# A change to a kernel

A Trainium2 kernel in Tile. Each change is traced through the code before it is run; then its result is given, and at the end why.

## The inputs

The reference program's inputs, by name, type and shape:

~~~text
x: float32 [16, 256, 32, 32]
L0_conv_w_proj: float32 [256, 768]
L0_conv_b_proj: float32 [768]
L0_conv_w_out: float32 [256, 256]
L0_conv_b_out: float32 [256]
L1_conv_gn1_w: float32 [256]
L1_conv_gn1_b: float32 [256]
L1_conv_gn2_w: float32 [256]
L1_conv_gn2_b: float32 [256]
L1_conv_qkv_w: float32 [768, 256]
L1_conv_proj_w: float32 [256, 256]
L1_conv_proj_b: float32 [256]
L1_conv_phys_bias: float32 [1, 8, 1, 1]
L1_conv_mlp_w1: float32 [1024, 256]
L1_conv_mlp_b1: float32 [1024]
L1_conv_mlp_w2: float32 [256, 1024]
L1_conv_mlp_b2: float32 [256]
~~~

## The kernel

This version passes the check below.

~~~python
from contextlib import ExitStack
import concourse.bass as bass
import concourse.tile as tile
from concourse import mybir
from concourse.masks import make_identity
from concourse._compat import with_exitstack
F32 = mybir.dt.float32
I32 = mybir.dt.int32
AF = mybir.ActivationFunctionType
ALU = mybir.AluOpType
AX = mybir.AxisListType
P = 128
GROUPS = 32
EPS = 1e-5
HEADS0, D0 = 4, 64
HEADS1, D1 = 8, 32
TB = 512
DEN_MAX = 1e25
DEN_MIN = 1e-20
class Later:
    def __init__(self):
        self.queue = []
    def after(self, steps, fn):
        self.queue.append([steps, fn])
    def tick(self):
        due = []
        for q in self.queue:
            q[0] -= 1
        due = [q for q in self.queue if q[0] <= 0]
        self.queue = [q for q in self.queue if q[0] > 0]
        for _, fn in due:
            fn()
    def flush(self):
        while self.queue:
            self.tick()
@with_exitstack
def kernel_body(
    ctx: ExitStack,
    tc: tile.TileContext,
    x: bass.AP,
    w_proj: bass.AP,
    b_proj: bass.AP,
    w_out: bass.AP,
    b_out: bass.AP,
    gn1_w: bass.AP,
    gn1_b: bass.AP,
    gn2_w: bass.AP,
    gn2_b: bass.AP,
    qkv_wT: bass.AP,
    proj_wT: bass.AP,
    proj_b: bass.AP,
    phys_bias: bass.AP,
    mlp_w1T: bass.AP,
    mlp_b1: bass.AP,
    mlp_w2T: bass.AP,
    mlp_b2: bass.AP,
    out: bass.AP,
):
    nc = tc.nc
    B, C, S = x.shape
    HID = mlp_w1T.shape[1]
    CC = C // P
    SB = S // P
    NT = S // TB
    HC = HID // P
    GSZ = C // GROUPS
    const = ctx.enter_context(tc.tile_pool(name="const", bufs=1))
    wp = const.tile([P, CC, 3, HEADS0, D0], F32, name="wp")
    for t in (1, 0, 2):
        for cc in range(CC):
            nc.scalar.dma_start(
                wp[:, cc, t],
                w_proj[cc * P : (cc + 1) * P, :].rearrange(
                    "p (h t d) -> p t h d", t=3, d=D0
                )[:, t],
            )
    bp = b_proj.rearrange("(g i t d) -> i t d g", i=2, t=3, d=D0)
    bqk = const.tile([P, 2, HEADS0 // 2], F32, name="bqk")
    for i in range(2):
        for t in range(2):
            nc.gpsimd.dma_start(bqk[i * D0 : (i + 1) * D0, t, :], bp[i, t])
    bv = const.tile([P, HEADS0, D0], F32, name="bv")
    nc.gpsimd.dma_start(
        bv,
        b_proj.rearrange("(h t d) -> t h d", t=3, d=D0)[2].partition_broadcast(P),
    )
    pb = const.tile([P, HEADS1], F32, name="pb")
    nc.gpsimd.dma_start(pb, phys_bias.partition_broadcast(P))
    def load_vec(v, n, name):
        t = const.tile([P, n], F32, name=name)
        nc.gpsimd.dma_start(t, v.rearrange("(c p) -> p c", p=P))
        return t
    bo = load_vec(b_out, CC, "bo")
    g1w = load_vec(gn1_w, CC, "g1w")
    g1b = load_vec(gn1_b, CC, "g1b")
    g2w = load_vec(gn2_w, CC, "g2w")
    g2b = load_vec(gn2_b, CC, "g2b")
    pjb = load_vec(proj_b, CC, "pjb")
    m1b = load_vec(mlp_b1, HC, "m1b")
    m2b = load_vec(mlp_b2, CC, "m2b")
    def load_mat(w, name):
        k, n = w.shape
        t = const.tile([P, k // P, n], F32, name=name)
        nc.scalar.dma_start(t, w.rearrange("(c p) n -> p c n", p=P))
        return t
    wo = load_mat(w_out, "wo")
    wq = load_mat(qkv_wT, "wq")
    wpj = load_mat(proj_wT, "wpj")
    w1 = load_mat(mlp_w1T, "w1")
    w2 = load_mat(mlp_w2T, "w2")
    ident = const.tile([P, P], F32, name="ident")
    make_identity(nc, ident)
    gind = const.tile([P, P // GSZ], F32, name="gind")
    nc.vector.tensor_reduce(
        gind, ident.rearrange("p (g j) -> p g j", j=GSZ), AX.X, ALU.add
    )
    gavg = const.tile([P, P // GSZ, GSZ], F32, name="gavg")
    nc.vector.tensor_scalar(
        gavg,
        gind.unsqueeze(2).to_broadcast([P, P // GSZ, GSZ]),
        1.0 / GSZ,
        None,
        ALU.mult,
    )
    gavg = gavg.rearrange("p g j -> p (g j)")
    mhalf = const.tile([P, CC], F32, name="mhalf")
    nc.gpsimd.memset(mhalf, -0.5)
    ones = const.tile([P, D0], F32, name="ones")
    nc.gpsimd.memset(ones, 1.0)
    ebias = const.tile([P, HEADS1], F32, name="ebias")
    nc.scalar.activation(ebias, pb, AF.Exp)
    eones = const.tile([P, HEADS1, D1], F32, name="eones")
    nc.vector.tensor_copy(eones, ebias.unsqueeze(2).to_broadcast([P, HEADS1, D1]))
    in_range = const.tile([P, 1], I32, name="in_range")
    with ExitStack() as first:
        first_pass(
            first, tc, x, out,
            dict(
                wp=wp, bqk=bqk, bv=bv, pb=pb, bo=bo, g1w=g1w, g1b=g1b, g2w=g2w,
                g2b=g2b, pjb=pjb, m1b=m1b, m2b=m2b, wo=wo, wq=wq, wpj=wpj, w1=w1,
                w2=w2, ident=ident, gavg=gavg, mhalf=mhalf, ones=ones, eones=eones,
                in_range=in_range,
            ),
        )
    good = nc.values_load(in_range[0:1, 0:1], min_val=0, max_val=1)
    with tc.If(good == 0):
        with ExitStack() as again:
            general_pass(
                again, tc, x, out,
                dict(
                    wp=wp, bqk=bqk, bv=bv, pb=pb, bo=bo, g1w=g1w, g1b=g1b, g2w=g2w,
                    g2b=g2b, pjb=pjb, m1b=m1b, m2b=m2b, wo=wo, wq=wq, wpj=wpj, w1=w1,
                    w2=w2, ident=ident, gavg=gavg, mhalf=mhalf,
                ),
            )
def first_pass(ctx, tc, x, out, k):
    nc = tc.nc
    B, C, S = x.shape
    CC, SB, NT = C // P, S // P, S // TB
    HC = k["w1"].shape[2] // P
    later = Later()
    act = ctx.enter_context(tc.tile_pool(name="act", bufs=1))
    work = ctx.enter_context(tc.tile_pool(name="work", bufs=2))
    small = ctx.enter_context(tc.tile_pool(name="small", bufs=2))
    ps_s = ctx.enter_context(
        tc.tile_pool(name="ps_s", bufs=3, space=bass.MemoryType.PSUM)
    )
    ps_a = ctx.enter_context(
        tc.tile_pool(name="ps_a", bufs=2, space=bass.MemoryType.PSUM)
    )
    def wide(name):
        return ps_s.tile([P, 2, TB], F32, tag="s", name=name)
    def bank(name):
        return ps_a.tile([P, TB], F32, tag="acc", name=name)
    blocks = 2 * B * NT * CC
    dsum = act.tile([P, blocks], F32, name="dsum")
    lsum = act.tile([P, blocks], F32, name="lsum")
    block = iter(range(blocks))
    def load_x(b):
        t = act.tile([P, CC, S], F32, tag="x", name=f"x_{b}", bufs=3)
        for cc in range(CC):
            nc.sync.dma_start(t[:, cc, :], x[b, cc * P : (cc + 1) * P, :])
        return t
    cols = [P]
    def product(o, w, r, **flags):
        for c0 in range(0, P, cols[0]):
            sl = slice(c0, c0 + cols[0])
            nc.tensor.matmul(o[sl], w[:, sl], r, **flags)
    def attention(layer, b, D, qT, kT, v_of, ones_of, scale, project):
        key = f"{layer}_{b}"
        G = P // D
        items = [(t, c) for t in range(NT) for c in range(CC)]
        units = [(i, kb) for i in range(len(items)) for kb in range(SB)]
        per = 6 // G
        steps = [units[n : n + per] for n in range(0, len(units), per)]
        res = act.tile([P, CC, S], F32, tag="res", name=f"res_{key}")
        accs, held, sums = {}, {}, {}
        def scores(i, kb):
            t, c = items[i]
            tiles = [wide(f"s_{key}_{i}_{kb}_{n}") for n in range(G // 2)]
            for g in range(G):
                nc.tensor.matmul(
                    tiles[g // 2][:, g % 2, :],
                    kT[g * D : (g + 1) * D, c, kb * P : (kb + 1) * P],
                    qT[g * D : (g + 1) * D, c, t * TB : (t + 1) * TB],
                    start=True,
                    stop=True,
                )
            es = []
            for n, s in enumerate(tiles):
                e = work.tile(
                    [P, 2, TB], F32, tag="e", name=f"e_{key}_{i}_{kb}_{n}", bufs=8
                )
                nc.scalar.activation(e, s, AF.Exp, scale=scale)
                es.append(e)
            return i, kb, es
        def weigh(i, kb, es):
            t, c = items[i]
            if kb == 0:
                accs[i] = bank(f"acc_{key}_{i}")
            for g in range(G):
                nc.tensor.matmul(
                    accs[i][g * D : (g + 1) * D, :],
                    v_of(c * G + g, kb),
                    es[g // 2][:, g % 2, :],
                    start=(kb == 0),
                    stop=(kb == SB - 1),
                )
            if kb == 0:
                held[i] = es
                return
            if kb == 1:
                sums[i] = [
                    work.tile([P, 2, TB], F32, tag="es", name=f"es_{key}_{i}_{n}", bufs=4)
                    for n in range(G // 2)
                ]
            for n, e in enumerate(es):
                d = sums[i][n]
                nc.vector.tensor_add(d, held[i][n] if kb == 1 else d, e)
            if kb == SB - 1:
                r = res[:, c, t * TB : (t + 1) * TB]
                nc.scalar.copy(r, accs.pop(i))
                later.after(2, lambda: normalise(i, r))
        def normalise(i, r):
            t, c = items[i]
            den = bank(f"den_{key}_{i}")
            for g in range(G):
                nc.tensor.matmul(
                    den[g * D : (g + 1) * D, :],
                    ones_of(c * G + g),
                    sums[i][g // 2][:, g % 2, :],
                    start=True,
                    stop=True,
                )
            at = next(block)
            d = work.tile([P, TB], F32, tag="d", name=f"d_{key}_{i}", bufs=1)
            nc.scalar.activation(
                d, den, AF.Identity, accum_out=dsum[:, at : at + 1]
            )
            nc.scalar.activation(
                den, den, AF.Exp, scale=-1.0 / DEN_MIN, accum_out=lsum[:, at : at + 1]
            )
            nc.vector.reciprocal(d, d)
            nc.vector.tensor_mul(r, r, d)
            if c == CC - 1:
                later.after(3, lambda: project(t, res))
        cols[0] = D
        pending = []
        for step in steps:
            now = [scores(*u) for u in step]
            for p in pending:
                weigh(*p)
            pending = now
            yield
        for p in pending:
            weigh(*p)
        yield
        cols[0] = P
    def out_proj(key, w, nk, src, bias, xs, t, stats):
        ps = wide(f"{key}_{t}")
        for co in range(CC):
            for kc in range(nk):
                product(
                    ps[:, co, :],
                    w[:, kc, co * P : (co + 1) * P],
                    src(kc),
                    start=(kc == 0),
                    stop=(kc == nk - 1),
                )
        for co in range(CC):
            y = xs[:, co, t * TB : (t + 1) * TB]
            nc.vector.scalar_tensor_tensor(
                y, ps[:, co, :], bias[:, co : co + 1], y, ALU.add, ALU.add
            )
            if stats is not None:
                nc.vector.bn_stats(stats[:, co, t, :], y)
    def group_norm(key, src, stats, gw, gb, y):
        st = {}
        def means():
            mv = small.tile([P, CC, 2], F32, tag="mv", name=f"mv_{key}")
            for cc in range(CC):
                nc.vector.bn_aggr(mv[:, cc, :], stats[:, cc].rearrange("p t k -> p (t k)"))
            mean_c = small.tile([P, CC], F32, tag="mean_c", name=f"mean_c_{key}")
            nc.vector.tensor_copy(mean_c, mv[:, :, 0])
            st.update(mv=mv, mean_c=mean_c)
            later.after(1, variances)
        def variances():
            ps = bank(f"gm_{key}")
            product(ps[:, :CC], k["gavg"], st["mean_c"], start=True, stop=True)
            mean = small.tile([P, CC], F32, tag="mean", name=f"mean_{key}")
            nc.vector.tensor_copy(mean, ps[:, :CC])
            dv = small.tile([P, CC], F32, tag="dv", name=f"dv_{key}")
            nc.vector.tensor_sub(dv, st["mean_c"], mean)
            nc.vector.tensor_mul(dv, dv, dv)
            tv = small.tile([P, CC], F32, tag="tv", name=f"tv_{key}")
            nc.vector.tensor_add(tv, dv, st["mv"][:, :, 1])
            st.update(mean=mean, tv=tv)
            later.after(1, apply)
        def apply():
            ps = bank(f"gv_{key}")
            product(ps[:, :CC], k["gavg"], st["tv"], start=True, stop=True)
            rstd = small.tile([P, CC], F32, tag="rstd", name=f"rstd_{key}")
            nc.vector.tensor_scalar(rstd, ps[:, :CC], EPS, None, ALU.add)
            nc.gpsimd.tensor_tensor(rstd, rstd, k["mhalf"], ALU.pow)
            a = small.tile([P, CC], F32, tag="ga", name=f"ga_{key}")
            nc.vector.tensor_mul(a, rstd, gw)
            ma = small.tile([P, CC], F32, tag="gma", name=f"gma_{key}")
            nc.vector.tensor_mul(ma, st["mean"], a)
            c = small.tile([P, CC], F32, tag="gc", name=f"gc_{key}")
            nc.vector.tensor_sub(c, gb, ma)
            for t in range(NT):
                sl = slice(t * TB, (t + 1) * TB)
                for cc in range(CC):
                    nc.vector.tensor_scalar(
                        y[:, cc, sl], src[:, cc, sl],
                        a[:, cc : cc + 1], c[:, cc : cc + 1], ALU.mult, ALU.add,
                    )
        means()
    def qkv(key, D, src, weights, b_qk, b_v, v_op, qT, kT, v_dst):
        def qk(ch, which, dst):
            ps = wide(f"qk_{key}_{ch}_{which}")
            for t in range(NT):
                for cc in range(CC):
                    product(
                        ps[:, t, :],
                        weights(cc, which)[:, ch * P : (ch + 1) * P],
                        src[:, cc, t * TB : (t + 1) * TB],
                        start=(cc == 0),
                        stop=(cc == CC - 1),
                    )
            d = dst[:, ch, :].rearrange("p (t s) -> p t s", t=NT)
            if b_qk is None:
                nc.scalar.copy(d, ps)
            else:
                nc.scalar.activation(
                    d, ps, AF.Identity, bias=b_qk[:, which, ch : ch + 1]
                )
        def v(half):
            ps = wide(f"v_{key}_{half}")
            n = SB // 2
            for i in range(n):
                sb = half * n + i
                o = ps[:, i // 2, (i % 2) * C : (i % 2 + 1) * C]
                for cc in range(CC):
                    product(
                        o,
                        src[:, cc, sb * P : (sb + 1) * P],
                        weights(cc, 2),
                        start=(cc == 0),
                        stop=(cc == CC - 1),
                    )
            H = C // D
            nc.vector.tensor_tensor(
                v_dst[:, half * n : (half + 1) * n],
                ps.rearrange("p a (b h d) -> p (a b) h d", b=2, d=D),
                b_v.unsqueeze(1).to_broadcast([P, n, H, D]),
                v_op,
            )
        pieces = []
        for ch in range(CC):
            pieces.append(lambda ch=ch: qk(ch, 1, kT))
            pieces.append(lambda ch=ch: qk(ch, 0, qT))
        return pieces + [lambda: v(0), lambda: v(1)]
    def qkv_0(b, xb):
        q = act.tile([P, CC, S], F32, tag="q0", name=f"q0_{b}")
        kk = act.tile([P, CC, S], F32, tag="k0", name=f"k0_{b}")
        v = act.tile([P, SB, HEADS0, D0], F32, tag="v0", name=f"v0_{b}")
        return (q, kk, v), qkv(
            f"a{b}", D0, xb,
            lambda cc, which: k["wp"][:, cc, which].rearrange("p h d -> p (h d)"),
            k["bqk"], k["bv"], ALU.add, q, kk, v,
        )
    def qkv_1(b, xn):
        q = act.tile([P, CC, S], F32, tag="q1", name=f"q1_{b}")
        kk = act.tile([P, CC, S], F32, tag="k1", name=f"k1_{b}")
        v = act.tile([P, SB, HEADS1, D1], F32, tag="v1", name=f"v1_{b}")
        return (q, kk, v), qkv(
            f"b{b}", D1, xn,
            lambda cc, which: k["wq"][:, cc, which * C : (which + 1) * C],
            None, k["eones"], ALU.mult, q, kk, v,
        )
    def attention_0(b, qkv_tiles, xb, norm):
        q, kk, v = qkv_tiles
        stats = small.tile([P, CC, NT, 6], F32, tag="st0", name=f"st0_{b}", bufs=2)
        def project(t, res):
            out_proj(
                f"o{b}", k["wo"], CC,
                lambda kc: res[:, kc, t * TB : (t + 1) * TB],
                k["bo"], xb, t, stats,
            )
            if t == NT - 1:
                norm(stats)
        return attention(
            "a", b, D0, q, kk, lambda h, kb: v[:, kb, h], lambda h: k["ones"],
            float(D0) ** -0.5, project,
        )
    def attention_1(b, qkv_tiles, xb, norm):
        q, kk, v = qkv_tiles
        stats = small.tile([P, CC, NT, 6], F32, tag="st1", name=f"st1_{b}", bufs=2)
        def project(t, res):
            out_proj(
                f"j{b}", k["wpj"], CC,
                lambda kc: res[:, kc, t * TB : (t + 1) * TB],
                k["pjb"], xb, t, stats,
            )
            if t == NT - 1:
                norm(stats)
        return attention(
            "b", b, D1, q, kk, lambda h, kb: v[:, kb, h], lambda h: k["eones"][:, h],
            float(D1) ** -0.5, project,
        )
    def mlp(b, xb, hn):
        gs = {}
        def hidden(t, hp):
            ps = wide(f"m1_{b}_{t}_{hp}")
            for n in range(2):
                hc = 2 * hp + n
                for cc in range(CC):
                    nc.tensor.matmul(
                        ps[:, n, :],
                        k["w1"][:, cc, hc * P : (hc + 1) * P],
                        hn[:, cc, t * TB : (t + 1) * TB],
                        start=(cc == 0),
                        stop=(cc == CC - 1),
                    )
                g = work.tile([P, TB], F32, tag="g", name=f"g_{b}_{t}_{hc}", bufs=16)
                nc.scalar.activation(
                    g, ps[:, n, :], AF.Gelu, bias=k["m1b"][:, hc : hc + 1]
                )
                gs[t, hc] = g
        def reduce(t, co, half):
            n = TB // 2
            ps = wide(f"m2_{b}_{t}_{co}_{half}")[:, 0, :n]
            for hc in range(HC):
                product(
                    ps,
                    k["w2"][:, hc, co * P : (co + 1) * P],
                    gs[t, hc][:, half * n : (half + 1) * n],
                    start=(hc == 0),
                    stop=(hc == HC - 1),
                )
            y = xb[:, co, t * TB + half * n : t * TB + (half + 1) * n]
            nc.vector.scalar_tensor_tensor(
                y, ps, k["m2b"][:, co : co + 1], y, ALU.add, ALU.add
            )
            if half:
                nc.sync.dma_start(
                    out[b, co * P : (co + 1) * P, t * TB : (t + 1) * TB],
                    xb[:, co, t * TB : (t + 1) * TB],
                )
        return (
            [lambda t=t, hp=hp: hidden(t, hp) for t in range(NT) for hp in range(HC // 2)],
            [
                lambda t=t, co=co, half=half: reduce(t, co, half)
                for t in range(NT) for co in range(CC) for half in range(2)
            ],
        )
    def run(stage, fill=None):
        for n, _ in enumerate(stage):
            later.tick()
            if fill and n in fill:
                fill[n]()
    def run_pieces(pieces):
        for piece in pieces:
            piece()
            later.tick()
    xs = {0: load_x(0)}
    tiles0, first_qkv = qkv_0(0, xs[0])
    run_pieces(first_qkv)
    hidden, outputs = [], []
    for b in range(B):
        if b + 1 < B:
            xs[b + 1] = load_x(b + 1)
        xn = act.tile([P, CC, S], F32, tag="res", name=f"xn_{b}")
        run(
            attention_0(
                b, tiles0, xs[b],
                lambda st, b=b, xn=xn: group_norm(
                    f"g{b}", xs[b], st, k["g1w"], k["g1b"], xn
                ),
            )
        )
        first_qkv = []
        if b + 1 < B:
            tiles0, first_qkv = qkv_0(b + 1, xs[b + 1])
        run_pieces(first_qkv if b == 0 else hidden)
        later.flush()
        fill = outputs + (first_qkv if b > 0 else [])
        last = NT * CC * SB - 1
        tiles1, second_qkv = qkv_1(b, xn)
        run_pieces(second_qkv)
        hn = act.tile([P, CC, S], F32, tag="gn", name=f"hn_{b}")
        run(
            attention_1(
                b, tiles1, xs[b],
                lambda st, b=b, hn=hn: group_norm(
                    f"h{b}", xs[b], st, k["g2w"], k["g2b"], hn
                ),
            ),
            {n * last // max(len(fill) - 1, 1): piece for n, piece in enumerate(fill)},
        )
        hidden, outputs = mlp(b, xs[b], hn)
    later.flush()
    run_pieces(hidden + outputs)
    ok = small.tile([P, 2], F32, name="ok", bufs=1)
    for j, (what, most) in enumerate(((dsum, DEN_MAX), (lsum, 1e-6))):
        top = small.tile([P, 1], F32, tag="top", name=f"top_{j}")
        nc.vector.tensor_reduce(top, what, AX.X, ALU.add)
        nc.vector.tensor_scalar(ok[:, j : j + 1], top, most, None, ALU.is_le)
    both = small.tile([P, 1], F32, name="both", bufs=1)
    nc.vector.tensor_mul(both, ok[:, 0:1], ok[:, 1:2])
    row = bank("ok_row")
    nc.tensor.transpose(row[0:1, :P], both, k["ident"])
    least = small.tile([P, 1], F32, name="least", bufs=1)
    nc.vector.tensor_reduce(least[0:1], row[0:1, :P], AX.X, ALU.min)
    nc.vector.tensor_copy(k["in_range"][0:1], least[0:1])
def general_pass(ctx, tc, x, out, k):
    nc = tc.nc
    B, C, S = x.shape
    CC, SB, NT, QT = C // P, S // P, S // TB, TB // P
    HC = k["w1"].shape[2] // P
    act = ctx.enter_context(tc.tile_pool(name="g_act", bufs=1))
    work = ctx.enter_context(tc.tile_pool(name="g_work", bufs=2))
    small = ctx.enter_context(tc.tile_pool(name="g_small", bufs=2))
    ps_s = ctx.enter_context(
        tc.tile_pool(name="g_ps_s", bufs=2, space=bass.MemoryType.PSUM)
    )
    ps_m = ctx.enter_context(
        tc.tile_pool(name="g_ps_m", bufs=4, space=bass.MemoryType.PSUM)
    )
    pbs = small.tile([P, HEADS1], F32, name="pbs", bufs=1)
    nc.vector.tensor_scalar(pbs, k["pb"], float(D1) ** 0.5, None, ALU.mult)
    def mm_tile(name):
        return ps_m.tile([P, TB], F32, tag="mm", name=name)
    def attention(key, H, D, qA, kA, vA, scale, bias, resT):
        nb = H // qA.shape[1]
        per = P // D
        for t in range(NT):
            tb = slice(t * TB, (t + 1) * TB)
            for h in range(H):
                lo, sl = (h % nb) * 64, h // nb
                nm = small.tile([P, QT], F32, tag="nm", name=f"nm_{key}_{t}_{h}")
                for j in range(QT):
                    qb = t * QT + j
                    s = ps_s.tile([P, NT, TB], F32, tag="s", name=f"m_{key}_{t}_{h}_{j}")
                    for u in range(NT):
                        nc.tensor.matmul(
                            s[:, u, :],
                            qA[lo : lo + D, sl, qb * P : (qb + 1) * P],
                            kA[lo : lo + D, sl, u * TB : (u + 1) * TB],
                            start=True,
                            stop=True,
                        )
                    nc.vector.tensor_reduce(
                        nm[:, j : j + 1], s, AX.XY, ALU.max, negate=True
                    )
                row = mm_tile(f"row_{key}_{t}_{h}")
                for j in range(QT):
                    nc.tensor.transpose(
                        row[0:1, j * P : (j + 1) * P], nm[:, j : j + 1], k["ident"]
                    )
                d = qA[lo + D : lo + D + 1, sl, tb]
                if bias is None:
                    nc.vector.tensor_copy(d, row[0:1, :])
                else:
                    nc.vector.tensor_scalar(
                        d, row[0:1, :], pbs[0:1, h : h + 1], None, ALU.subtract
                    )
                acc = mm_tile(f"acc_{key}_{t}_{h}")
                for kb in range(SB):
                    s = ps_s.tile([P, NT, TB], F32, tag="s", name=f"w_{key}_{t}_{h}_{kb}")
                    nc.tensor.matmul(
                        s[:, 0, :],
                        kA[lo : lo + D + 1, sl, kb * P : (kb + 1) * P],
                        qA[lo : lo + D + 1, sl, tb],
                        start=True,
                        stop=True,
                    )
                    e = work.tile([P, TB], F32, tag="e", name=f"e_{key}_{t}_{h}_{kb}")
                    nc.scalar.activation(
                        e, s[:, 0, :], AF.Exp, scale=scale,
                        bias=0.0 if bias is None else bias[:, h : h + 1],
                    )
                    nc.tensor.matmul(
                        acc[: 2 * D, :],
                        vA[:, kb, h].rearrange("p o d -> p (o d)"),
                        e,
                        start=(kb == 0),
                        stop=(kb == SB - 1),
                    )
                rden = work.tile([P, TB], F32, tag="rden", name=f"rden_{key}_{t}_{h}")
                nc.vector.reciprocal(rden[:D, :], acc[D : 2 * D, :])
                r0 = (h % per) * D
                nc.vector.tensor_mul(
                    resT[r0 : r0 + D, h // per, tb], acc[:D, :], rden[:D, :]
                )
    def out_proj(key, w, nk, src, bias, xs, t, stats):
        for co in range(CC):
            ps = mm_tile(f"{key}_{t}_{co}")
            for kc in range(nk):
                nc.tensor.matmul(
                    ps,
                    w[:, kc, co * P : (co + 1) * P],
                    src(kc),
                    start=(kc == 0),
                    stop=(kc == nk - 1),
                )
            y = xs[:, co, t * TB : (t + 1) * TB]
            nc.vector.scalar_tensor_tensor(
                y, ps, bias[:, co : co + 1], y, ALU.add, ALU.add
            )
            if stats is not None:
                nc.vector.bn_stats(stats[:, co, t, :], y)
    def group_norm(key, src, stats, gw, gb):
        def tiny(name):
            return small.tile([P, CC], F32, tag=name, name=f"{name}_{key}")
        mv = small.tile([P, CC, 2], F32, tag="mv", name=f"mv_{key}")
        for cc in range(CC):
            nc.vector.bn_aggr(mv[:, cc, :], stats[:, cc].rearrange("p t k -> p (t k)"))
        mean_c, mean, dv, sq, tv = (tiny(n) for n in ("mean_c", "mean", "dv", "sq", "tv"))
        ve, rstd, a, ma, c = (tiny(n) for n in ("ve", "rstd", "a", "ma", "c"))
        nc.vector.tensor_copy(mean_c, mv[:, :, 0])
        ps = mm_tile(f"gm_{key}")
        nc.tensor.matmul(ps[:, :CC], k["gavg"], mean_c, start=True, stop=True)
        nc.vector.tensor_copy(mean, ps[:, :CC])
        nc.vector.tensor_sub(dv, mean_c, mean)
        nc.vector.tensor_mul(sq, dv, dv)
        nc.vector.tensor_add(tv, sq, mv[:, :, 1])
        ps2 = mm_tile(f"gv_{key}")
        nc.tensor.matmul(ps2[:, :CC], k["gavg"], tv, start=True, stop=True)
        nc.vector.tensor_scalar(ve, ps2[:, :CC], EPS, None, ALU.add)
        nc.gpsimd.tensor_tensor(rstd, ve, k["mhalf"], ALU.pow)
        nc.vector.tensor_mul(a, rstd, gw)
        nc.vector.tensor_mul(ma, mean, a)
        nc.vector.tensor_sub(c, gb, ma)
        y = act.tile([P, CC, S], F32, tag="gn", name=f"gn_{key}")
        for cc in range(CC):
            nc.vector.tensor_scalar(
                y[:, cc, :], src[:, cc, :],
                a[:, cc : cc + 1], c[:, cc : cc + 1], ALU.mult, ALU.add,
            )
        return y
    def qkv(key, H, D, src, weights, b_qk, b_v):
        nb, per = (1, 2) if D == 64 else (2, 4)
        qA = act.tile([P, H // nb, S], F32, tag="qA", name=f"qA_{key}")
        kA = act.tile([P, H // nb, S], F32, tag="kA", name=f"kA_{key}")
        vA = act.tile([P, SB, H, 2, D], F32, tag="vA", name=f"vA_{key}")
        for i in range(nb):
            nc.gpsimd.memset(kA[i * 64 + D : i * 64 + D + 1], 1.0)
        nc.gpsimd.memset(vA[:, :, :, 1, :], 1.0)
        for ch in range(CC):
            for which, dst in ((0, qA), (1, kA)):
                for t in range(NT):
                    ps = mm_tile(f"qk_{key}_{ch}_{which}_{t}")
                    for cc in range(CC):
                        nc.tensor.matmul(
                            ps,
                            weights(cc, which)[:, ch * P : (ch + 1) * P],
                            src[:, cc, t * TB : (t + 1) * TB],
                            start=(cc == 0),
                            stop=(cc == CC - 1),
                        )
                    for i in range(per):
                        h = ch * per + i
                        lo = (h % nb) * 64
                        d = dst[lo : lo + D, h // nb, t * TB : (t + 1) * TB]
                        p = ps[i * D : (i + 1) * D, :]
                        if b_qk is None:
                            nc.vector.tensor_copy(d, p)
                        else:
                            bias = b_qk[i * D : (i + 1) * D, which, ch : ch + 1]
                            nc.vector.tensor_scalar(d, p, bias, None, ALU.add)
        for sb in range(SB):
            ps = mm_tile(f"v_{key}_{sb}")
            for cc in range(CC):
                nc.tensor.matmul(
                    ps[:, :C],
                    src[:, cc, sb * P : (sb + 1) * P],
                    weights(cc, 2),
                    start=(cc == 0),
                    stop=(cc == CC - 1),
                )
            psv = ps[:, :C].rearrange("p (h d) -> p h d", d=D)
            if b_v is None:
                nc.vector.tensor_copy(vA[:, sb, :, 0, :], psv)
            else:
                nc.vector.tensor_tensor(vA[:, sb, :, 0, :], psv, b_v, ALU.add)
        return qA, kA, vA
    with tc.For_i(0, B, 1) as b:
        xb = act.tile([P, CC, S], F32, tag="x", name="gx")
        nc.sync.dma_start(
            xb, x[bass.ds(b, 1)].rearrange("o (c p) s -> p (o c) s", p=P)
        )
        res = act.tile([P, CC, S], F32, tag="res", name="gres")
        st = small.tile([P, CC, NT, 6], F32, tag="st", name="gst0")
        attention(
            "ga", HEADS0, D0,
            *qkv(
                "ga", HEADS0, D0, xb,
                lambda cc, which: k["wp"][:, cc, which].rearrange("p h d -> p (h d)"),
                k["bqk"], k["bv"],
            ),
            float(D0) ** -0.5, None, res,
        )
        for t in range(NT):
            out_proj(
                "go", k["wo"], CC, lambda kc: res[:, kc, t * TB : (t + 1) * TB],
                k["bo"], xb, t, st,
            )
        xn = group_norm("gg", xb, st, k["g1w"], k["g1b"])
        res1 = act.tile([P, CC, S], F32, tag="res", name="gres1")
        st1 = small.tile([P, CC, NT, 6], F32, tag="st", name="gst1")
        attention(
            "gb", HEADS1, D1,
            *qkv(
                "gb", HEADS1, D1, xn,
                lambda cc, which: k["wq"][:, cc, which * C : (which + 1) * C],
                None, None,
            ),
            float(D1) ** -0.5, k["pb"], res1,
        )
        for t in range(NT):
            out_proj(
                "gj", k["wpj"], CC, lambda kc: res1[:, kc, t * TB : (t + 1) * TB],
                k["pjb"], xb, t, st1,
            )
        hn = group_norm("gh", xb, st1, k["g2w"], k["g2b"])
        for t in range(NT):
            g = act.tile([P, HC, TB], F32, tag="g", name=f"gg_{t}")
            for hc in range(HC):
                ps = mm_tile(f"gm1_{t}_{hc}")
                for cc in range(CC):
                    nc.tensor.matmul(
                        ps,
                        k["w1"][:, cc, hc * P : (hc + 1) * P],
                        hn[:, cc, t * TB : (t + 1) * TB],
                        start=(cc == 0),
                        stop=(cc == CC - 1),
                    )
                nc.scalar.activation(
                    g[:, hc, :], ps, AF.Gelu, bias=k["m1b"][:, hc : hc + 1]
                )
            out_proj("gm2", k["w2"], HC, lambda kc: g[:, kc, :], k["m2b"], xb, t, None)
        nc.sync.dma_start(
            out[bass.ds(b, 1)].rearrange("o (c p) s -> p (o c) s", p=P), xb
        )
def kernel(**inputs):
    import numpy as _np
    import concourse.bacc as _bacc
    import concourse.tile as _tile
    from concourse import mybir as _mybir
    from concourse.bass_utils import run_bass_kernel_spmd as _run
    x = _np.asarray(inputs["x"])
    B, C, H, W = x.shape
    given = {"x": x.reshape(B, C, H * W)}
    for name in (
        "L0_conv_w_proj", "L0_conv_b_proj", "L0_conv_w_out", "L0_conv_b_out",
        "L1_conv_gn1_w", "L1_conv_gn1_b", "L1_conv_gn2_w", "L1_conv_gn2_b",
        "L1_conv_qkv_w", "L1_conv_proj_w", "L1_conv_proj_b", "L1_conv_phys_bias",
        "L1_conv_mlp_w1", "L1_conv_mlp_b1", "L1_conv_mlp_w2", "L1_conv_mlp_b2",
    ):
        a = _np.asarray(inputs[name])
        if name in ("L1_conv_qkv_w", "L1_conv_proj_w", "L1_conv_mlp_w1", "L1_conv_mlp_w2"):
            a = a.T
        elif name == "L1_conv_phys_bias":
            a = a.reshape(-1)
        given[name] = a
    nc = _bacc.Bacc("TRN2", target_bir_lowering=False, num_devices=1)
    arrays, args = {}, []
    for name, a in given.items():
        a = _np.ascontiguousarray(a)
        arrays[f"in_{name}_dram"] = a
        args.append(nc.dram_tensor(f"in_{name}_dram", a.shape, _mybir.dt.from_np(a.dtype), kind="ExternalInput").ap())
    args.append(nc.dram_tensor("out_0_dram", (B, C, H * W), F32, kind="ExternalOutput").ap())
    with _tile.TileContext(nc) as tc:
        kernel_body(tc, *args)
    r = _run(nc, [arrays], core_ids=[0])
    return r.results[0]["out_0_dram"].reshape(B, C, H, W)
~~~

## The check

Each version is built for the chip and then run in the instruction-level simulator with its race detector on. The run must end, and the outputs must be finite and agree with the reference within bounds. A version can fail by a data race, a semaphore race, a deadlock, NaN or inf, wrong values, a read of memory that it has not written, or a refusal by the build. The simulator fills memory that was never written with NaN and refuses most reads of bytes that still belong to an earlier tile. Tile gives a tile its slot at its first write; tiles of one tag take their slots in the order in which the code first writes them, while other ready work may be reordered; a deadlock over slots is found when the kernel is built. The race detector takes semaphore waits and drains, with what follows from them, as order. Queue order serves between TensorE's matmuls and transposes, except in the row-tile case below; on another engine it does not order a compute instruction's write after an earlier compute instruction's read, whatever the distance. It also counts as data races, when nothing orders them, two engines on one PSUM bank and 32-partition quadrant, reads included; two matmuls from different row tiles of one tiling mode into one bank and quadrant; and two Pool instructions in which different Q7 cores both read or both write the same 16 partitions, the cores being counted from each operand's start partition. A wait on an engine's compute instruction covers its earlier compute instructions. Most reads of SBUF or PSUM bytes last written under another tensor's name are refused, padding included.

## Change 1, to the kernel above

~~~diff
--- before.py
+++ after.py
@@ -190,10 +190,14 @@
         key = f"{layer}_{b}"
         G = P // D
         items = [(t, c) for t in range(NT) for c in range(CC)]
+        if G > 2:
+            items.sort(key=lambda tc: tc[1])
         units = [(i, kb) for i in range(len(items)) for kb in range(SB)]
         per = 6 // G
         steps = [units[n : n + per] for n in range(0, len(units), per)]
-        res = act.tile([P, CC, S], F32, tag="res", name=f"res_{key}")
+        res = []
+        if G == 2:
+            res.append(act.tile([P, CC, S], F32, tag="res", name=f"res_{key}"))
         accs, held, sums = {}, {}, {}
         def scores(i, kb):
             t, c = items[i]
@@ -238,7 +242,9 @@
                 d = sums[i][n]
                 nc.vector.tensor_add(d, held[i][n] if kb == 1 else d, e)
             if kb == SB - 1:
-                r = res[:, c, t * TB : (t + 1) * TB]
+                if not res:
+                    res.append(act.tile([P, CC, S], F32, tag="res", name=f"res_{key}"))
+                r = res[0][:, c, t * TB : (t + 1) * TB]
                 nc.scalar.copy(r, accs.pop(i))
                 later.after(2, lambda: normalise(i, r))
         def normalise(i, r):
@@ -263,7 +269,7 @@
             nc.vector.reciprocal(d, d)
             nc.vector.tensor_mul(r, r, d)
             if c == CC - 1:
-                later.after(3, lambda: project(t, res))
+                later.after(3, lambda: project(t, res[0]))
         cols[0] = D
         pending = []
         for step in steps:
@@ -294,7 +300,7 @@
             )
             if stats is not None:
                 nc.vector.bn_stats(stats[:, co, t, :], y)
-    def group_norm(key, src, stats, gw, gb, y):
+    def group_norm(key, src, stats, gw, gb, tag, out_tile):
         st = {}
         def means():
             mv = small.tile([P, CC, 2], F32, tag="mv", name=f"mv_{key}")
@@ -328,6 +334,8 @@
             nc.vector.tensor_mul(ma, st["mean"], a)
             c = small.tile([P, CC], F32, tag="gc", name=f"gc_{key}")
             nc.vector.tensor_sub(c, gb, ma)
+            y = act.tile([P, CC, S], F32, tag=tag, name=f"gn_{key}")
+            out_tile.append(y)
             for t in range(NT):
                 sl = slice(t * TB, (t + 1) * TB)
                 for cc in range(CC):
@@ -337,50 +345,48 @@
                     )
         means()
     def qkv(key, D, src, weights, b_qk, b_v, v_op, qT, kT, v_dst):
-        def qk(ch, which, dst):
-            ps = wide(f"qk_{key}_{ch}_{which}")
-            for t in range(NT):
-                for cc in range(CC):
-                    product(
-                        ps[:, t, :],
-                        weights(cc, which)[:, ch * P : (ch + 1) * P],
-                        src[:, cc, t * TB : (t + 1) * TB],
-                        start=(cc == 0),
-                        stop=(cc == CC - 1),
-                    )
-            d = dst[:, ch, :].rearrange("p (t s) -> p t s", t=NT)
+        def qk(ch, which, t):
+            ps = wide(f"qk_{key}_{ch}_{which}_{t}")[:, 0]
+            for cc in range(CC):
+                product(
+                    ps,
+                    weights(cc, which)[:, ch * P : (ch + 1) * P],
+                    src[:, cc, t * TB : (t + 1) * TB],
+                    start=(cc == 0),
+                    stop=(cc == CC - 1),
+                )
+            d = (kT if which else qT)[:, ch, t * TB : (t + 1) * TB]
             if b_qk is None:
                 nc.scalar.copy(d, ps)
             else:
                 nc.scalar.activation(
                     d, ps, AF.Identity, bias=b_qk[:, which, ch : ch + 1]
                 )
-        def v(half):
-            ps = wide(f"v_{key}_{half}")
-            n = SB // 2
-            for i in range(n):
-                sb = half * n + i
-                o = ps[:, i // 2, (i % 2) * C : (i % 2 + 1) * C]
+        def v(n):
+            ps = wide(f"v_{key}_{n}")[:, 0]
+            for i in range(2):
+                sb = 2 * n + i
                 for cc in range(CC):
                     product(
-                        o,
+                        ps[:, i * C : (i + 1) * C],
                         src[:, cc, sb * P : (sb + 1) * P],
                         weights(cc, 2),
                         start=(cc == 0),
                         stop=(cc == CC - 1),
                     )
-            H = C // D
             nc.vector.tensor_tensor(
-                v_dst[:, half * n : (half + 1) * n],
-                ps.rearrange("p a (b h d) -> p (a b) h d", b=2, d=D),
-                b_v.unsqueeze(1).to_broadcast([P, n, H, D]),
+                v_dst[:, 2 * n : 2 * n + 2],
+                ps.rearrange("p (b h d) -> p b h d", b=2, d=D),
+                b_v.unsqueeze(1).to_broadcast([P, 2, C // D, D]),
                 v_op,
             )
-        pieces = []
-        for ch in range(CC):
-            pieces.append(lambda ch=ch: qk(ch, 1, kT))
-            pieces.append(lambda ch=ch: qk(ch, 0, qT))
-        return pieces + [lambda: v(0), lambda: v(1)]
+        return (
+            [
+                lambda ch=ch, which=which, t=t: qk(ch, which, t)
+                for ch in range(CC) for which in (1, 0) for t in range(NT)
+            ],
+            [lambda n=n: v(n) for n in range(SB // 2)],
+        )
     def qkv_0(b, xb):
         q = act.tile([P, CC, S], F32, tag="q0", name=f"q0_{b}")
         kk = act.tile([P, CC, S], F32, tag="k0", name=f"k0_{b}")
@@ -439,7 +445,7 @@
                     nc.tensor.matmul(
                         ps[:, n, :],
                         k["w1"][:, cc, hc * P : (hc + 1) * P],
-                        hn[:, cc, t * TB : (t + 1) * TB],
+                        hn[0][:, cc, t * TB : (t + 1) * TB],
                         start=(cc == 0),
                         stop=(cc == CC - 1),
                     )
@@ -485,36 +491,38 @@
             piece()
             later.tick()
     xs = {0: load_x(0)}
-    tiles0, first_qkv = qkv_0(0, xs[0])
-    run_pieces(first_qkv)
+    tiles0, (first_qk, first_v) = qkv_0(0, xs[0])
+    run_pieces(first_qk + first_v)
     hidden, outputs = [], []
+    last = NT * CC * SB - 1
     for b in range(B):
         if b + 1 < B:
             xs[b + 1] = load_x(b + 1)
-        xn = act.tile([P, CC, S], F32, tag="res", name=f"xn_{b}")
+        xn = []
         run(
             attention_0(
                 b, tiles0, xs[b],
                 lambda st, b=b, xn=xn: group_norm(
-                    f"g{b}", xs[b], st, k["g1w"], k["g1b"], xn
+                    f"g{b}", xs[b], st, k["g1w"], k["g1b"], "res", xn
                 ),
             )
         )
-        first_qkv = []
+        first = []
         if b + 1 < B:
-            tiles0, first_qkv = qkv_0(b + 1, xs[b + 1])
-        run_pieces(first_qkv if b == 0 else hidden)
+            tiles0, (first_qk, first_v) = qkv_0(b + 1, xs[b + 1])
+            first = first_qk + first_v
+        run_pieces(first if b == 0 else hidden)
         later.flush()
-        fill = outputs + (first_qkv if b > 0 else [])
-        last = NT * CC * SB - 1
-        tiles1, second_qkv = qkv_1(b, xn)
-        run_pieces(second_qkv)
-        hn = act.tile([P, CC, S], F32, tag="gn", name=f"hn_{b}")
+        tiles1, (qk, v) = qkv_1(b, xn[0])
+        n = len(qk) // CC
+        run_pieces(qk[:n] + v)
+        fill = qk[n:] + outputs + (first if b > 0 else [])
+        hn = []
         run(
             attention_1(
                 b, tiles1, xs[b],
                 lambda st, b=b, hn=hn: group_norm(
-                    f"h{b}", xs[b], st, k["g2w"], k["g2b"], hn
+                    f"h{b}", xs[b], st, k["g2w"], k["g2b"], "gn", hn
                 ),
             ),
             {n * last // max(len(fill) - 1, 1): piece for n, piece in enumerate(fill)},
~~~

### Trace

1. Hunks in order.
   - `attention`: items sorted by c when G > 2; `res` becomes a list, made at once for G == 2 and otherwise at the first `kb == SB - 1` (tag "res", the `act` default of one slot).
   - `r` and `project` use `res[0]`.
   - `group_norm`: takes a tag and a list, and makes `y` inside `apply`.
   - `qkv`: `qk` is split per t, `v` into SB // 2 pieces; each uses half of a "s" tile (two banks, three slots). It returns two lists.
   - `hidden`: reads `hn[0]`.
   - Main loop: `xn` and `hn` are lists; before attention 1 only `qk[:n] + v` run; `qk[n:]` moves into `fill`.

2. Shapes. `HEADS0 * D0` = 256 = C, so CC = 2. The passing code writes `ps[:, t, :]` for all t into a [P, 2, TB] tile and views `dst[:, ch, :]` as NT blocks, so NT = 2, S = 1024, SB = 8. Then `last` = 2*2*8 - 1 = 31. For layer 1, G = 4, `per` = 6 // 4 = 1, and there are 32 steps. Sorted items are (0,0), (1,0), (0,1), (1,1), so c = 1 begins at unit 16.

3. Lists and lambdas. Is `xn[0]` present when `qkv_1(b, xn[0])` runs? `later.flush()` stands just above it, and drains whatever is left of project, means, variances and apply; `out_tile.append(y)` has then run. `hn[0]` is read inside the `hidden` pieces, which run after the next attention 0 for b < B-1, or after the final `later.flush()`. The last project of attention 1 trails its end by a few ticks and the norm by two more, and attention 0 has 2*2*8/3 rounded up, plus one, = 12 ticks. The list is filled in time.

4. The `qk` and `v` pieces. `ps = wide(...)[:, 0]` is [P, 512], one bank. `product` slices its partitions by `cols[0]`, 32 during attention 1, so column tiles 0/32/64/96 write separate quadrants. `v(n)` puts two 256-column groups in one bank, each with start on its first matmul; the first group is complete before the second begins, so clearing bits loses no sum. `ps.rearrange("p (b h d) -> p b h d", b=2, d=D)` is [P, 2, C/D, D], which matches the destination and `b_v` broadcast. n = 0..3 covers sb 0..7. These are sound.

5. Which q/k is computed before attention 1? `qk` holds 8 pieces ordered by ch, then which (1, 0), then t. `n = len(qk) // CC` = 4, so `qk[:4]` is all of ch 0: k t0, k t1, q t0, q t1. `qk[4:]` is ch 1 in the same order, and goes first in `fill`.

6. When do those fills run for b = 0? `outputs` is [] and `first` is added only `if b > 0`, so `fill` has 4 entries whatever B is. The keys `n * last // 3` are 0, 10, 20, 31. Thus k ch1 t0 runs after step 0, k ch1 t1 after step 10, q ch1 t0 after step 20 and q ch1 t1 after step 31.

7. Who writes `qT[..., c=1, 0:512]` before unit 16 reads it? `scores` at step 16 runs `qT[g * D : (g + 1) * D, c, t * TB : (t + 1) * TB]` with c = 1, t = 0. The only writer in image 0 is the piece after step 20. Units 16 to 20 are therefore traced as reads ahead of the write, and item (1,1), units 24 to 31, precedes its q piece at 31 entirely. For b = 0 the bytes of `q1_0` there are never written before: NaN or an unwritten read, if the program reaches the simulator.

8. Does the build get that far? The slot of tag "res" goes `res_a_0`, then `xn_0`, then `res_b_0`. `xn_0` is the `src` of the ch 1 pieces, so its last readers are traced after steps 10, 20 and 31. `res_b_0` is first written by `nc.scalar.copy(r, accs.pop(i))` when weigh(0, 7) is traced, at step 8. The slot can go to `res_b_0` only once every access to `xn_0` is done, including the piece after step 31.

9. Can those later readers go ahead of that copy? Work may be reordered, so the question is whether the piece at 31 depends on the copy.
   - Tag "acc" has two slots. Order of first writes: `acc_b_0_0` (step 1), `acc_b_0_1` (weigh(1, 0), step 9), then `den_b_0_0`: `later.after(2, ...)` set in step 8 fires at the tick after step 9.
   - `den_b_0_0` needs the slot of acc 0 or acc 1. Each is released only by its own `nc.scalar.copy` into `res_b_0`, which waits for `xn_0`.
   - `acc` for item 2 comes after `den_b_0_0` in the tag, so weigh(2, 0), unit 16, cannot start.
   - Each layer 1 unit makes two "e" tiles of eight slots. With units 16 and on unweighed, units 16 to 19 fill all eight; unit 20's `Exp` has no slot.
   - Unit 20's two "s" tiles then stay occupied, and with three slots the scores of units 21 to 31 cannot all be given one. The piece after step 31 takes an "s" tile after them in the tag's order, so it never starts.
   The cycle closes: copy to `res_b_0` → release of `xn_0` → q ch1 t1 piece → "s" slots → "e" slots → weigh of unit 16 → "acc" slot → copy to `res_b_0`.

10. Would the early write by the piece at step 20 alone escape it? It hardly matters, since the one at 31 is enough. Later images differ: with 24 fills the keys begin 0, 1, 2, 4, all before step 8; with 12 fills they are 0, 2, 5, 8, where the piece after step 8 reads `xn` once more after the traced copy but needs nothing from it. The fault belongs to b = 0, which always runs.

11. Remaining places. Delayed `res` for layer 1 leaves the two layers' tag order unchanged. `dsum` columns are taken by `next(block)`, 2*B*NT*CC in all, and sorting changes only which item gets which. With c sorted, `project(t)` fires at `c == CC - 1`, when c = 0 of that t is already normalised; t = 1 stays last, so `norm(stats)` still follows t = 0. Sound.

12. Weighing. Two faults stand, both in image 0: q of ch 1 is read before it is written, and the single "res" slot is wanted by `res_b_0` while `xn_0` still has readers that depend on it. The first would show only in the simulator; a deadlock over slots is found when the kernel is built, so it is met first and on every schedule. The forecast is a deadlock at build, with an unwritten read as the next candidate.

Verdict before the run: it deadlocks (chance of passing: 2 in 100).

### Result

The version deadlocked.

~~~text
DeadlockException: Deadlock detected!
Tile x_3_2832 (needed by I-2833, InstDMACopy from kernel.py::182) is waiting for a slot of tag 'x' of pool 'act' (bufs=3); all of that tag's slots are held by x_0_135, x_1_197, x_2_1265.
Tile res_b_0_802 (needed by I-803, InstTensorCopy from kernel.py::248) is waiting for a slot of tag 'res' of pool 'act' (bufs=1); all of that tag's slots are held by gn_g0_572.
Tile den_b_0_0_819 (needed by I-820, InstMatmult from kernel.py::254) is waiting for a slot of tag 'acc' of pool 'ps_a' (bufs=2); all of that tag's slots are held by acc_b_0_0_683, acc_b_0_1_814.
Tile es_b_0_2_0_993 (needed by I-995, InstTensorTensor from kernel.py::243) is waiting for a slot of tag 'es' of pool 'work' (bufs=4); all of that tag's slots are held by es_b_0_0_0_702, es_b_0_0_1_703, es_b_0_1_0_843, es_b_0_1_1_844.
Tile e_b_0_2_4_0_1019 (needed by I-1020, InstActivation from kernel.py::218) is waiting for a slot of tag 'e' of pool 'work' (bufs=8); all of that tag's slots are held by e_b_0_2_0_0_943, e_b_0_2_0_1_945, e_b_0_2_1_0_960, e_b_0_2_1_1_962, e_b_0_2_2_0_985, e_b_0_2_2_1_987, e_b_0_2_3_0_1003, e_b_0_2_3_1_1005.
Tile s_b_0_2_5_1_1040 (needed by I-1043, InstMatmult from kernel.py::206) is waiting for a slot of tag 's' of pool 'ps_s' (bufs=3); all of that tag's slots are held by s_b_0_2_4_0_1013, s_b_0_2_4_1_1014, s_b_0_2_5_0_1039.
If the tiles on a line above must be live at the same time, raise bufs= for their tag or give some of them another tag.
  line 803, in kernel: with _tile.TileContext(nc) as tc:
~~~

## Trying a fix

Steps 6 to 9 found it: `res_b_0_802` lacks the slot of `gn_g0_572`, while `den_b_0_0_819`, `e_b_0_2_4_0_1019` and `s_b_0_2_5_1_1040` queue behind. The fill keys set it off. Every `qk[n:]` piece must precede step 8, hence fixed keys 0 to 3, which also cure step 7.

~~~diff
--- before.py
+++ after.py
@@ -517,5 +517,6 @@
         n = len(qk) // CC
         run_pieces(qk[:n] + v)
-        fill = qk[n:] + outputs + (first if b > 0 else [])
+        early = dict(enumerate(qk[n:]))
+        fill = outputs + (first if b > 0 else [])
         hn = []
         run(
@@ -526,5 +527,11 @@
                 ),
             ),
-            {n * last // max(len(fill) - 1, 1): piece for n, piece in enumerate(fill)},
+            {
+                **early,
+                **{
+                    n + m * (last - n) // max(len(fill) - 1, 1): piece
+                    for m, piece in enumerate(fill)
+                },
+            },
         )
         hidden, outputs = mlp(b, xs[b], hn)
~~~

The four channel 1 pieces follow steps 0 to 3, before the copy into `res_b_0` at step 8 and the reads from step 16. Other fills use keys 4 to 31: with 20 pieces, `m * 27 // 19` stays distinct, and with 8 also, so none is lost. Tile sizes and slot counts stay as they were. The remaining risk is a race or slot cycle that the deadlock hid, such as around the sorted items or half-used "s" tiles; none was found in the code. Chance of passing: 88 in 100.

The patched version passed the check.

The pass confirms that running the four pieces after steps 0 to 3 clears the deadlock and leaves no unwritten read for the simulator; it was not run on a chip. The patch cures the fault and keeps the change, giving up only the spread of these pieces over the steps. "must precede step 8" is stricter than needed: by step 10 of the trace, a piece after step 8 needs nothing from the copy.

## Why change 1 failed

A tile that takes over the only slot of its tag waits for every access to the tile before it, so none of those accesses may depend on the newcomer's first write. This follows from tag `res` having `bufs=1`. Before the change, `run_pieces(second_qkv)` stood ahead of `attention_1`, so every reader of `xn` was traced before the copy into `res`, and all of q and k before `scores`.

On a chip. The build stops while the instructions are being ordered, so no program exists and nothing reaches a chip.

The trace in hindsight. The forecast of the trace was right, by the reported cause. Step 9 decided it: its chain of "acc", "e" and "s" slots matches the message, though it omits `es`, also full, and the waiting `x` tile. Steps 6, 8 and 10 also hold when recounted. The tile that steps 8 and 9 call `xn_0` is printed under its new name, `gn_g0`.

Step 7's second fault, q of c = 1 read from unit 16 on while its pieces come after steps 20 and 31, is real in the code but was not reached by the failing run. The patched version lacks it: those pieces follow steps 2 and 3.

To carry over. When producer pieces are moved into a loop that interleaves them with their consumers, compute each piece's step for the shortest fill list. Check that it precedes the first read of its result, and that it does not depend on the first write of the tile that takes over its input's only slot.
